# A change to a kernel

A Trainium2 kernel in Tile for eight cores. Each change is traced through the code before it is run; then its result is given, and at the end why.

## The inputs

From the reference program:

~~~python
kernel_name = 'mk_conv_preact_d1_conv_nchw128_cfd58e'
_drawn_inputs = setup_float32
def setup_float32(seed: int = 0):
    np.random.seed(seed)
    _w = jnp.asarray
    def _rec_inputs():
        import jax
        import jax.numpy as jnp
        _gk = jax.random.key(0)
        x = -0.0003929 + 0.9999 * jax.random.normal(jax.random.fold_in(_gk, 1), (2, 128, 256, 256), jnp.float32)
        return x
    x = _rec_inputs()
    def _L0_conv_setup():
        import jax, jax.numpy as jnp
        import numpy as np
        BS = 4
        NH = 8
        DH = 32
        DIN = 128
        DOUT = 128
        H = 256
        W = 256
        B = 2
        key = jax.random.key(0)
        k1, k2, k3 = jax.random.split(key, 3)
        x = jax.random.normal(k1, (B, DIN, H, W), jnp.float32)
        w_in = jax.random.normal(k2, (3 * NH * DH, DIN), jnp.float32) * 0.05
        b_in = jnp.full((3 * NH * DH,), 0.01, jnp.float32)
        w_out = jax.random.normal(k3, (DOUT, NH * DH), jnp.float32) * 0.05
        b_out = jnp.full((DOUT,), 0.01, jnp.float32)
        d = jnp.abs(jnp.arange(4 * BS, dtype=jnp.float32) - 2 * BS) ** 2.0
        vals = 1.0 / 16.0 * (d[:, None] + d[None, :]).reshape(-1)
        pce = jnp.tile(vals[None, :], (NH, 1)).astype(jnp.float32)
        return {'x': x, 'w_in': w_in, 'b_in': b_in, 'w_out': w_out, 'b_out': b_out, 'pce': pce}
    _L0_conv_all = _L0_conv_setup()
    _L0_conv_in = {k: v for k, v in _L0_conv_all.items() if k in ('w_in', 'b_in', 'w_out', 'b_out', 'pce', )}
    del _L0_conv_all
    return {
        "x": x,
        "L0_conv_w_in": _L0_conv_in["w_in"],
        "L0_conv_b_in": _L0_conv_in["b_in"],
        "L0_conv_w_out": _L0_conv_in["w_out"],
        "L0_conv_b_out": _L0_conv_in["b_out"],
        "L0_conv_pce": _L0_conv_in["pce"],
    }
def setup_float32(seed=0):
    import zlib
    import numpy as np
    out = dict(_drawn_inputs(seed))
    spreads = {'L0_conv_b_in': (0.009999999776482582, 0.2), 'L0_conv_b_out': (0.009999999776482582, 0.2)}
    factors = {}
    for name, (base, spread) in spreads.items():
        noise = np.random.default_rng([zlib.crc32(name.encode()), seed]).standard_normal(out[name].shape)
        drawn = base * np.exp(spread * noise) if base else spread * noise
        out[name] = jnp.asarray(drawn.astype(out[name].dtype))
    for name, factor in factors.items():
        out[name] = (out[name] * factor).astype(out[name].dtype)
    return out
def setup_inputs():
    return {k: jnp.asarray(v).astype(jnp.bfloat16) for k, v in setup_float32(0).items()}
~~~

## The kernel

This version passes the check below.

~~~python
import numpy as np
import ml_dtypes
import concourse.bass as bass
from concourse import mybir
from concourse.replica_groups import get_cc_xor_peer_info
BF = mybir.dt.bfloat16
F32 = mybir.dt.float32
ACT = mybir.ActivationFunctionType
ALU = mybir.AluOpType
AX = mybir.AxisListType
NBF = ml_dtypes.bfloat16
POOL = mybir.EngineType.Pool
def input_shard_spec():
    return {}
def tables():
    ident = np.eye(128, dtype=np.float32)
    ones = np.zeros((128, 32), np.float32)
    for p in range(128):
        ones[p, p // 16] = 1.0
    sel = np.zeros((128, 2, 128), np.float32)
    for s in range(4):
        for a in range(8):
            sel[32 * s + a, a // 4, 32 * (a % 4):32 * (a % 4) + 32] = 1.0
    grp = np.zeros((128, 128), np.float32)
    for p in range(128):
        grp[p, 4 * (p // 4):4 * (p // 4) + 4] = 1.0
    valid = np.full((1, 264, 264), -1e30, np.float32)
    valid[:, 4:260, 4:260] = 0.0
    core = np.zeros((8, 128, 16), np.float32)
    for r in range(8):
        core[r, :, 8] = float(r != 0)
        core[r, :, 9] = float(r != 7)
    return ident, ones, sel, grp, core, valid
def slow_path(tc, ins, out, xpad, vmap, cbf, grp_d):
    nc = tc.nc
    x, w_in, b_in = ins["x"], ins["L0_conv_w_in"], ins["L0_conv_b_in"]
    w_out, b_out, pce = ins["L0_conv_w_out"], ins["L0_conv_b_out"], ins["L0_conv_pce"]
    QS = 1.0 / float(np.sqrt(32.0))
    with (
        tc.sbuf_pool(name="slowsb", bufs=1) as cp,
        tc.psum_pool(name="slowps", bufs=1) as pp,
    ):
        wraw = cp.tile([128, 6, 128], BF, name="s_wraw")
        nc.sync.dma_start(out=wraw[:], in_=w_in[:, :].rearrange("(n p) c -> p n c", p=128))
        woraw = cp.tile([128, 256], BF, name="s_woraw")
        nc.sync.dma_start(out=woraw[:], in_=w_out[:, :])
        cb = cp.tile([128, 416], BF, name="s_cb")
        nc.sync.dma_start(out=cb[:], in_=cbf[:, :])
        ident = cb[:, 0:128]
        grp = cp.tile([128, 128], F32, name="s_grp")
        nc.sync.dma_start(out=grp[:], in_=grp_d[0, :, 16:144])
        bb = cp.tile([128, 8], BF, name="s_bb")
        nc.sync.dma_start(out=bb[:, 0:6].unsqueeze(2), in_=b_in[:].rearrange("(n p o) -> p n o", p=128, o=1))
        nc.sync.dma_start(out=bb[:, 6:7], in_=b_out[:].rearrange("(p o) -> p o", o=1))
        raw = cp.tile([128, 192], BF, name="s_raw")
        nc.vector.memset(raw[:], 0.0)
        for qr in range(4):
            for qc in range(4):
                p0 = 4 * qr + qc
                src = bass.AP(pce.tensor if hasattr(pce, "tensor") else pce, 68 - 16 * qc - qr, [[256, 8], [1, 188]])
                nc.sync.dma_start(out=raw[p0:128:16, 0:188], in_=src)
        nb = cp.tile([128, 12, 12], F32, name="s_nb")
        nc.vector.tensor_scalar(
            nb[:], raw[:].rearrange("p (c r) -> p r c", r=16)[:, 0:12, :], -1.0, None, op0=ALU.mult
        )
        zt = cp.tile([128, 1056], BF, name="s_zt")
        nc.vector.memset(zt[:], 0.0)
        onerow = cp.tile([128, 128], BF, name="s_one")
        nc.vector.memset(onerow[:], 1.0)
        qbd = cp.tile([128, 2, 128], BF, name="s_qbd")
        nc.vector.memset(qbd[:], 0.0)
        wT = cp.tile([128, 8, 128], BF, name="s_wT")
        for i in range(8):
            tp = pp.tile([128, 128], BF, tag="s_a", name=f"s_tp{i}")
            nc.tensor.transpose(tp[:], wraw[:, i, :] if i < 6 else woraw[:, 128 * (i - 6):128 * (i - 5)], ident)
            nc.vector.tensor_copy(wT[:, i, :], tp[:])
        for b in range(2):
            xp = xpad[b]
            nc.sync.dma_start(out=xp[:, 4:260, 4:260], in_=x[b, :, :, :])
            for r in (0, 260):
                nc.sync.dma_start(out=xp[:, r:r + 4, :], in_=zt[:].rearrange("p (a b) -> p a b", a=4))
                nc.sync.dma_start(out=xp[:, 4:260, r:r + 4], in_=zt[:, 0:1024].rearrange("p (a b) -> p a b", b=4))
            bst = cp.tile([128, 128, 6], F32, tag="s_bst", name=f"s_bst{b}")
            for q in range(8):
                xc = cp.tile([128, 32, 256], BF, tag="s_xc", name=f"s_xc{b}_{q}")
                nc.sync.dma_start(out=xc[:], in_=x[b, :, 32 * q:32 * q + 32, :])
                for k in range(16):
                    nc.vector.bn_stats(bst[:, 16 * q + k, :], xc[:, 2 * k:2 * k + 2, :].rearrange("p a b -> p (a b)"))
            mv = cp.tile([128, 2], F32, tag="s_mv", name=f"s_mv{b}")
            nc.vector.bn_aggr(mv[:], bst[:].rearrange("p a b -> p (a b)"))
            sq = cp.tile([128, 1], F32, tag="s_sq", name=f"s_sq{b}")
            nc.vector.tensor_tensor(sq[:], mv[:, 0:1], mv[:, 0:1], op=ALU.mult)
            nc.vector.tensor_tensor(mv[:, 1:2], mv[:, 1:2], sq[:], op=ALU.add)
            gp = pp.tile([128, 2], F32, tag="s_a", name=f"s_gp{b}")
            nc.tensor.matmul(gp[:], grp[:], mv[:], start=True, stop=True)
            gm = cp.tile([128, 2], F32, tag="s_gm", name=f"s_gm{b}")
            nc.vector.tensor_scalar(gm[:], gp[:], 0.25, None, op0=ALU.mult)
            nc.vector.tensor_tensor(sq[:], gm[:, 0:1], gm[:, 0:1], op=ALU.mult)
            nc.vector.tensor_tensor(gm[:, 1:2], gm[:, 1:2], sq[:], op=ALU.subtract)
            nc.vector.tensor_scalar(gm[:, 1:2], gm[:, 1:2], 0.0, 1e-5, op0=ALU.max, op1=ALU.add)
            rs = cp.tile([128, 1], F32, tag="s_rs", name=f"s_rs{b}")
            nc.scalar.activation(rs[:], gm[:, 1:2], ACT.Ln)
            nc.scalar.activation(rs[:], rs[:], ACT.Exp, scale=-0.5)
            mh = cp.tile([128, 2], BF, tag="s_mh", name=f"s_mh{b}")
            nc.vector.tensor_copy(mh[:, 0:1], gm[:, 0:1])
            nc.vector.tensor_tensor(mh[:, 1:2], gm[:, 0:1], mh[:, 0:1], op=ALU.subtract)
            wS = cp.tile([128, 6, 128], BF, tag="s_wS", name=f"s_wS{b}")
            nc.vector.tensor_scalar(wS[:, 0:2, :], wT[:, 0:2, :], rs[:], QS, op0=ALU.mult, op1=ALU.mult)
            nc.vector.tensor_scalar(wS[:, 2:6, :], wT[:, 2:6, :], rs[:], None, op0=ALU.mult)
            bqv = cp.tile([128, 4], F32, tag="s_bqv", name=f"s_bqv{b}")
            for i, (wi, sc) in enumerate([(0, QS), (1, QS), (4, 1.0), (5, 1.0)]):
                nc.vector.tensor_scalar(bqv[:, i:i + 1], bb[:, wi:wi + 1], sc, None, op0=ALU.mult)
                bp = pp.tile([128, 2], F32, tag="s_a", name=f"s_bp{b}{i}")
                nc.tensor.matmul(bp[:], wS[:, wi, :], mh[:], start=True, stop=True)
                for k in range(2):
                    nc.vector.tensor_tensor(bqv[:, i:i + 1], bqv[:, i:i + 1], bp[:, k:k + 1], op=ALU.subtract)
            bvb = cp.tile([128, 2], BF, tag="s_bvb", name=f"s_bvb{b}")
            nc.vector.tensor_copy(bvb[:], bqv[:, 2:4])
            yb = pp.tile([128, 1], F32, tag="s_a", name=f"s_yb{b}")
            for hg in range(2):
                nc.tensor.matmul(yb[:], wT[:, 6 + hg, :], bvb[:, hg:hg + 1], start=hg == 0, stop=hg == 1)
            bo = cp.tile([128, 1], F32, tag="s_bo", name=f"s_bo{b}")
            nc.vector.tensor_tensor(bo[:], yb[:], bb[:, 6:7], op=ALU.add)
            with tc.For_i(0, 256, 4) as i:
                with tc.For_i(0, 256, 4) as j:
                    xw = cp.tile([128, 12, 12], BF, tag="s_xw", name=f"s_xw{b}")
                    nc.sync.dma_start(out=xw[:], in_=xp[:, bass.ds(i, 12), bass.ds(j, 12)])
                    vm = cp.tile([128, 12, 12], BF, tag="s_vm", name=f"s_vm{b}")
                    nc.sync.dma_start(out=vm[0:1], in_=vmap[0:1, bass.ds(i, 12), bass.ds(j, 12)])
                    xf = xw[:].rearrange("p a b -> p (a b)")
                    xq = xw[:, 4:8, 4:8]
                    kp = pp.tile([128, 2, 144], F32, tag="s_k", name=f"s_kp{b}")
                    qp = pp.tile([128, 2, 16], F32, tag="s_a", name=f"s_qp{b}")
                    for hg in range(2):
                        nc.tensor.matmul(kp[:, hg], wS[:, 2 + hg, :], xf, start=True, stop=True)
                        nc.tensor.matmul(qp[:, hg].rearrange("p (a b) -> p a b", a=4), wS[:, hg, :], xq, start=True, stop=True)
                    kw = cp.tile([128, 2, 144], BF, tag="s_kw", name=f"s_kw{b}")
                    nc.vector.tensor_copy(kw[:], kp[:])
                    for h in range(8):
                        hg, a = divmod(h, 4)
                        pr = slice(32 * a, 32 * a + 32)
                        nc.vector.tensor_scalar(
                            qbd[pr, hg, 16 * h:16 * h + 16], qp[pr, hg, :], bqv[pr, hg:hg + 1], None, op0=ALU.add
                        )
                    sc = pp.tile([128, 144], F32, tag="s_s", name=f"s_sc{b}")
                    nc.tensor.matmul(sc[:], qbd[:, 0, :], kw[:, 0, :], start=True, stop=False)
                    nc.tensor.matmul(sc[:], qbd[:, 1, :], kw[:, 1, :], start=False, stop=False)
                    nc.tensor.matmul(
                        sc[:], onerow[0:1, :], vm[0:1].rearrange("p a b -> p (a b)"), start=False, stop=True
                    )
                    s = cp.tile([128, 144], F32, tag="s_sb", name=f"s_sb{b}")
                    nc.vector.tensor_tensor(s[:], sc[:], nb[:].rearrange("p a b -> p (a b)"), op=ALU.add)
                    mx = cp.tile([128, 2], F32, tag="s_mx", name=f"s_mx{b}")
                    nc.vector.tensor_reduce(mx[:, 0:1], s[:], axis=AX.X, op=ALU.max)
                    nc.vector.tensor_scalar(s[:], s[:], mx[:, 0:1], None, op0=ALU.subtract)
                    p_ = cp.tile([128, 144], F32, tag="s_p", name=f"s_p{b}")
                    nc.scalar.activation(p_[:], s[:], ACT.Exp, accum_out=mx[:, 1:2])
                    nc.vector.reciprocal(mx[:, 1:2], mx[:, 1:2])
                    pb = cp.tile([128, 144], BF, tag="s_pb", name=f"s_pb{b}")
                    nc.vector.tensor_scalar(pb[:], p_[:], mx[:, 1:2], None, op0=ALU.mult)
                    t1 = pp.tile([128, 2, 128], BF, tag="s_t", name=f"s_t{b}")
                    nc.tensor.transpose(t1[:, 0, :], pb[:, 0:128], ident)
                    nc.tensor.transpose(t1[0:16, 1, :], pb[:, 128:144], ident)
                    pT = cp.tile([128, 2, 128], BF, tag="s_pT", name=f"s_pT{b}")
                    nc.vector.tensor_copy(pT[:, 0, :], t1[:, 0, :])
                    nc.vector.tensor_copy(pT[0:16, 1, :], t1[0:16, 1, :])
                    vp = pp.tile([128, 2, 256], F32, tag="s_v", name=f"s_vp{b}")
                    wv = wS[:, 4:6, :].rearrange("p a b -> p (a b)")
                    nc.tensor.matmul(vp[:, 0, :], xf[:, 0:128], wv, start=True, stop=True)
                    nc.tensor.matmul(vp[0:16, 1, :], xf[:, 128:144], wv, start=True, stop=True)
                    vw = cp.tile([128, 2, 256], BF, tag="s_vw", name=f"s_vw{b}")
                    nc.scalar.activation(vw[:, 0, :], vp[:, 0, :], ACT.Copy)
                    nc.scalar.activation(vw[0:16, 1, :], vp[0:16, 1, :], ACT.Copy)
                    op = pp.tile([128, 2, 64], F32, tag="s_o", name=f"s_o{b}")
                    for hg in range(2):
                        f = slice(128 * hg, 128 * hg + 128)
                        c = slice(64 * hg, 64 * hg + 64)
                        nc.tensor.matmul(op[:, hg], vw[:, 0, f], pT[:, 0, c], start=True, stop=False)
                        nc.tensor.matmul(op[:, hg], vw[0:16, 1, f], pT[0:16, 1, c], start=False, stop=True)
                    on = cp.tile([128, 2, 16], BF, tag="s_on", name=f"s_on{b}")
                    for a in range(4):
                        pr = slice(32 * a, 32 * a + 32)
                        nc.vector.tensor_copy(on[pr, :, :], op[pr, :, 16 * a:16 * a + 16])
                    y = pp.tile([128, 4, 4], F32, tag="s_y", name=f"s_y{b}")
                    for hg in range(2):
                        nc.tensor.matmul(
                            y[:].rearrange("p a b -> p (a b)"), wT[:, 6 + hg, :], on[:, hg, :], start=hg == 0, stop=hg == 1
                        )
                    yo = cp.tile([128, 4, 4], BF, tag="s_yo", name=f"s_yo{b}")
                    nc.vector.scalar_tensor_tensor(yo[:], y[:], bo[:], xq, op0=ALU.add, op1=ALU.add)
                    nc.sync.dma_start(out=out[b, :, bass.ds(i, 4), bass.ds(j, 4)], in_=yo[:])
def kernel(tc, ins, outs):
    nc = tc.nc
    x, out = ins["x"], outs[0]
    w_in, b_in = ins["L0_conv_w_in"], ins["L0_conv_b_in"]
    w_out, b_out, pce = ins["L0_conv_w_out"], ins["L0_conv_b_out"], ins["L0_conv_pce"]
    ident_np, ones_np, sel_np, grp_np, core_np, valid_np = tables()
    cbf = nc.inline_tensor(np.concatenate([ident_np, ones_np, sel_np.reshape(128, 256)], 1).astype(NBF), name="cbf")
    core_d = nc.inline_tensor(np.concatenate([core_np, np.broadcast_to(grp_np, (8, 128, 128))], 2), name="core_tab")
    vmap = nc.inline_tensor(valid_np.astype(NBF), name="vmap")
    xpad = [nc.dram_tensor(f"xpad{b}", [128, 264, 264], BF) for b in range(2)]
    land = [nc.dram_tensor(f"landing{i}", [128, 256, 256], BF) for i in range(2)]
    QS = 1.0 / float(np.sqrt(32.0))
    turn = [0]
    def bank():
        turn[0] += 1
        return f"m{turn[0] % 3}"
    keep = tc.sbuf_pool(name="keep", bufs=1)
    verdict = keep.__enter__().tile([1, 1], mybir.dt.int32, name="verdict")
    with (
        tc.sbuf_pool(name="const", bufs=1) as cp,
        tc.sbuf_pool(name="work", bufs=2) as wp,
        tc.psum_pool(name="ps", bufs=1) as pp,
        tc.tile_pool(name="vd", bufs=3, space=bass.MemoryType.DRAM) as dp,
    ):
        nc.scalar.preload_act_table_set("natural_log_exp_and_others")
        SP, PE, AC, DV = (mybir.EngineType.SP, mybir.EngineType.PE, mybir.EngineType.Activation, mybir.EngineType.DVE)
        order = tc.manual_schedule(engines={PE, AC, DV, POOL, SP})
        order.__enter__()
        wraw = cp.tile([128, 6, 128], BF, name="wraw")
        nc.scalar.dma_start(out=wraw[:], in_=w_in[:, :].rearrange("(n p) c -> p n c", p=128))
        woraw = cp.tile([128, 256], BF, name="woraw")
        nc.scalar.dma_start(out=woraw[:], in_=w_out[:, :])
        cb = cp.tile([128, 416], BF, name="cb")
        nc.scalar.dma_start(out=cb[:], in_=cbf[:, :])
        ident, ones, sel = cb[:, 0:128], cb[:, 128:160], cb[:, 160:416].rearrange("p (g d) -> p g d", g=2)
        bb = cp.tile([128, 8], BF, name="bb")
        nc.gpsimd.dma_start(out=bb[:, 0:6].unsqueeze(2), in_=b_in[:].rearrange("(n p o) -> p n o", p=128, o=1))
        nc.gpsimd.dma_start(out=bb[:, 6:7], in_=b_out[:].rearrange("(p o) -> p o", o=1))
        pt = cp.tile([128, 205], BF, name="pt")
        for wa in range(4):
            src = bass.AP(pce.tensor if hasattr(pce, "tensor") else pce, 16 * wa, [[256, 8], [1, 4], [1, 205]])
            nc.gpsimd.dma_start(out=pt[wa:128:4, :], in_=src)
        pid = nc.sync.partition_id()
        xb = [cp.tile([128, 256, 40], BF, name=f"xb{b}") for b in range(2)]
        xv = [t[:, :, :] for t in xb]
        xrow = x.rearrange("b c h w -> b c (h w)")
        def xload(b, row, n):
            nc.sync.dma_start(
                out=xv[b][:, row:row + n, :],
                in_=xrow[b, :, bass.ds(32 * pid + (256 * row - 4), 256 * n)].rearrange("c (h w) -> c h w", w=256)[:, :, 0:40],
            )
        def xload_ends(b):
            for c, n, src in ((4, 32, 32 * pid), (0, 4, 4 * ((63 * pid) // 8)), (36, 4, 4 * (63 - (63 * (7 - pid)) // 8))):
                nc.sync.dma_start(out=xv[b][:, 0:256:255, c:c + n], in_=x[b, :, 0:256:255, bass.ds(src, n)])
        NKB, NVB = 3, 4
        kbd = [cp.tile([128, 2, 40, 4, 16], BF, name=f"kbd{i}") for i in range(NKB)]
        vbd = [cp.tile([128, 40, 128], BF, name=f"vbd{i}") for i in range(NVB)]
        SH = [(0, 2560), (2560, 2560), (5120, 2048), (7168, 1024)]
        spare = [kbd[2][:].rearrange("p g j h k -> p (g j h k)"), vbd[3][:].rearrange("p a b -> p (a b)")]
        share = [spare[q // 2][:, (SH[q][0] % 5120):(SH[q][0] % 5120) + SH[q][1]] for q in range(4)]
        for q in range(4):
            nc.sync.dma_start(out=share[q], in_=xrow[0, :, bass.ds(8192 * pid + SH[q][0], SH[q][1])])
        xload(0, 1, 31)
        xload(0, 32, 32)
        xload_ends(0)
        coret = cp.tile([128, 144], F32, name="coret")
        nc.sync.dma_start(out=coret[:].unsqueeze(1), in_=core_d[bass.ds(pid, 1), :, :].rearrange("a p f -> p a f"))
        corec, grp = coret[:, 0:16], coret[:, 16:144]
        nc.vector.memset(kbd[0][:], 0.0)
        nc.vector.memset(kbd[1][:], 0.0)
        nc.gpsimd.memset(vbd[0][:], 0.0)
        nc.gpsimd.memset(vbd[1][:], 0.0)
        wT = cp.tile([128, 6, 128], BF, name="wT")
        woT = cp.tile([128, 2, 128], BF, name="woT")
        for i in range(8):
            tp = pp.tile([128, 128], BF, tag=bank(), name=f"tp{i}")
            src = wraw[:, i, :] if i < 6 else woraw[:, 128 * (i - 6):128 * (i - 5)]
            nc.tensor.transpose(tp[:], src, ident)
            nc.scalar.activation(wT[:, i, :] if i < 6 else woT[:, i - 6, :], tp[:], ACT.Copy)
        bst = cp.tile([128, 16, 6], F32, name="bst")
        def stat(b, k):
            nc.vector.bn_stats(bst[:, k, :], xv[b][:, 16 * k:16 * k + 16, 4:36])
        def moments(mine, n=16):
            nc.vector.bn_aggr(mine[:], bst[:, 0:n].rearrange("p a b -> p (a b)"))
            nc.vector.tensor_tensor(msq[:], mine[:, 0:1], mine[:, 0:1], op=ALU.mult)
            nc.vector.tensor_tensor(mine[:, 1:2], mine[:, 1:2], msq[:], op=ALU.add)
        asum = cp.tile([128, 2, 6], F32, name="asum")
        junk = wp.tile([128, 512], BF, tag="stg", name="junk")
        nd = na = 0
        for q in range(4):
            for k in range(SH[q][1] // 512):
                part = share[q][:, 512 * k:512 * k + 512]
                if k < (2, 2, 1, 1)[q]:
                    nc.scalar.activation(junk[:], part, ACT.Identity, accum_out=asum[:, 0, na:na + 1])
                    nc.scalar.activation(junk[:], part, ACT.Square, accum_out=asum[:, 1, na:na + 1])
                    na += 1
                else:
                    nc.vector.bn_stats(bst[:, nd, :], part)
                    nd += 1
        ept = cp.tile([128, 205], BF, name="ept")
        nc.scalar.activation(ept[:], pt[:], ACT.Exp, scale=-1.0)
        def warm(k):
            wt = pp.tile([128, 2, 512], F32, tag="s", name="warm")
            for _ in range(k):
                nc.tensor.matmul(wt[:, 0, :], wT[:, 0, :], kbd[0][:].rearrange("p g j h k -> p (g j h k)")[:, 0:512], start=True, stop=True)
        warm(36)
        mine = [cp.tile([128, 2], F32, name=f"mine{b}") for b in range(2)]
        every = [cp.tile([128, 8, 2], F32, name=f"every{b}") for b in range(2)]
        msq = cp.tile([128, 1], F32, name="msq")
        moments(mine[0], 10)
        adev = cp.tile([128, 2], F32, name="adev")
        nc.vector.tensor_reduce(adev[:], asum[:], axis=AX.X, op=ALU.add)
        nc.vector.tensor_scalar(adev[:], adev[:], 1.0 / 8192.0, None, op0=ALU.mult)
        nc.vector.scalar_tensor_tensor(mine[0][:], mine[0][:], 5120.0 / 8192.0, adev[:], op0=ALU.mult, op1=ALU.add)
        with tc.collective(replica_groups=[list(range(8))], shared_outs=[every[0][:]], sems=1) as cc:
            cc.remote_dma_broadcast_einops(every[0][:], mine[0][:], remote_sem=cc.sems[0], repeat="R p f -> S p R f")
            nc.gpsimd.memset(xv[0][:, 64, 0:1], 0.0)
            cc.wait_inc(cc.sems[0], 16, acquire=[every[0][:]])
        for row, n in ((64, 32), (96, 32), (128, 64), (192, 63)):
            xload(0, row, n)
        t2 = cp.tile([128, 3, 3, 4, 4], BF, name="t2")
        ev = ept[:]
        for u in range(3):
            src = bass.AP(ev.tensor, ev.offset + 76 - 4 * u, [list(ev.ap[0]), [64, 3], [-16, 4], [-1, 4]])
            nc.gpsimd.tensor_copy(t2[:, u], src)
        eb = cp.tile([128, 3, 3, 8, 16], BF, name="eb")
        CG = [1, 2, 0]
        for g in range(3):
            for dh in range(3):
                r0 = (CG[g] - dh) % 3
                n = len(range(r0, 8, 3))
                nc.gpsimd.tensor_copy(
                    eb[:, g, :, r0:8:3, :],
                    t2[:, :, dh].rearrange("p u a w -> p u (a w)").unsqueeze(2).to_broadcast([128, 3, n, 16]),
                )
        for k, row in enumerate((0, 7)):
            nc.gpsimd.tensor_scalar(eb[:, 2, :, row, :], eb[:, 2, :, row, :], corec[:, 8 + k:9 + k], None, op0=ALU.mult)
        nc.gpsimd.memset(kbd[2][:], 0.0)
        nc.gpsimd.memset(vbd[2][:], 0.0)
        wl = [(0, QS), (1, QS), (4, 1.0), (5, 1.0)]
        bqvs = [cp.tile([128, 4], F32, name=f"bqv{b}") for b in range(2)]
        wSs = [cp.tile([128, 6, 128], BF, name=f"wS{b}") for b in range(2)]
        mbs = [cp.tile([128, 2], BF, name=f"mb{b}") for b in range(2)]
        bos = [cp.tile([128, 1], F32, name=f"bo{b}") for b in range(2)]
        for b in range(2):
            for i, (wi, sc) in enumerate(wl):
                nc.vector.tensor_scalar(bqvs[b][:, i:i + 1], bb[:, wi:wi + 1], sc, None, op0=ALU.mult)
        st = cp.tile([128, 2], F32, name="st")
        mv = cp.tile([128, 2], F32, name="mv")
        var = cp.tile([128, 1], F32, name="var")
        sd = cp.tile([128, 1], F32, name="sd")
        rs = cp.tile([128, 1], F32, name="rs")
        bvb = cp.tile([128, 2], BF, name="bvb")
        def scale_stats(b):
            nc.vector.tensor_reduce(st[:], every[b][:].rearrange("p r f -> p f r"), axis=AX.X, op=ALU.add)
            gp = pp.tile([128, 2], F32, tag=bank(), name=f"gp{b}")
            nc.tensor.matmul(gp[:], grp, st[:], start=True, stop=True)
            nc.vector.tensor_scalar(mv[:], gp[:], 1.0 / 32.0, None, op0=ALU.mult)
            if b == 0:
                warm(8)
        def scale_weights(b):
            nc.vector.tensor_tensor(var[:], mv[:, 0:1], mv[:, 0:1], op=ALU.mult)
            nc.vector.tensor_tensor(var[:], mv[:, 1:2], var[:], op=ALU.subtract)
            nc.vector.tensor_scalar(var[:], var[:], 0.0, 1e-5, op0=ALU.max, op1=ALU.add)
            nc.vector.tensor_copy(mbs[b][:, 0:1], mv[:, 0:1])
            nc.vector.tensor_tensor(mbs[b][:, 1:2], mv[:, 0:1], mbs[b][:, 0:1], op=ALU.subtract)
            nc.scalar.activation(sd[:], var[:], ACT.Ln)
            nc.scalar.activation(rs[:], sd[:], ACT.Exp, scale=-0.5)
            nc.vector.tensor_scalar(wSs[b][:, 4:6, :], wT[:, 4:6, :], rs[:], None, op0=ALU.mult)
            nc.vector.tensor_scalar(wSs[b][:, 0:2, :], wT[:, 0:2, :], rs[:], QS, op0=ALU.mult, op1=ALU.mult)
            nc.vector.tensor_scalar(wSs[b][:, 2:4, :], wT[:, 2:4, :], rs[:], None, op0=ALU.mult)
        pgood = cp.tile([128, 2], F32, name="pgood")
        psq = cp.tile([128, 205], F32, name="psq")
        nc.vector.tensor_tensor(psq[:], pt[:], pt[:], op=ALU.mult)
        nc.vector.tensor_reduce(pgood[:, 1:2], psq[:], axis=AX.X, op=ALU.max)
        nc.vector.tensor_scalar(pgood[:, 0:1], pgood[:, 1:2], 400.0, None, op0=ALU.is_le)
        def biases(b, part):
            bqv = bqvs[b]
            for i in part:
                bp = pp.tile([128, 2], F32, tag=bank(), name=f"bp{b}{i}")
                nc.tensor.matmul(bp[:], wSs[b][:, wl[i][0], :], mbs[b][:], start=True, stop=True)
                for k in range(2):
                    nc.vector.tensor_tensor(bqv[:, i:i + 1], bqv[:, i:i + 1], bp[:, k:k + 1], op=ALU.subtract)
        def round_bias(b):
            nc.vector.tensor_copy(bvb[:], bqvs[b][:, 2:4])
        def out_bias(b):
            yb = pp.tile([128, 1], F32, tag=bank(), name=f"yb{b}")
            for hg in range(2):
                nc.tensor.matmul(yb[:], woT[:, hg, :], bvb[:, hg:hg + 1], start=hg == 0, stop=hg == 1)
            nc.vector.tensor_tensor(bos[b][:], yb[:], bb[:, 6:7], op=ALU.add)
        scale_stats(0)
        scale_weights(0)
        qr = cp.tile([128, 2, 16, 128], BF, name="qr")
        vd = [nc.dram_tensor(f"vd{b}", [64, 10, 16, 256], BF) for b in range(2)]
        wvs = [w[:, 4:6, :].rearrange("p a b -> p (a b)") for w in wSs]
        def mt(name):
            return pp.tile([128, 512], F32, tag=bank(), name=name)
        kns = {}
        def kpart(n, hg, a, eng=None, ceng=None):
            b, t = divmod(n, 16)
            if n not in kns:
                kns[n] = wp.tile([128, 2, 4, 160], BF, tag="kn", name=f"kn{n}")
            kn = kns[n]
            ps = mt(f"kp{n}_{hg}{a}")
            for jj in range(2):
                c0 = 16 * t + 8 * a + 4 * jj
                nc.tensor.matmul(
                    ps[:, 160 * jj:160 * jj + 160].rearrange("p (i h w) -> p h i w", w=4, h=4),
                    wSs[b][:, 2 + hg, :],
                    xv[b][:, c0:c0 + 4, :].rearrange("p h (i w) -> p h i w", w=4),
                    start=True, stop=True,
                )
            dst = kn[:, hg, 2 * a:2 * a + 2].rearrange("p j k -> p (j k)")
            if eng == "act":
                nc.scalar.activation(dst, ps[:, 0:320], ACT.Copy)
            else:
                nc.vector.tensor_copy(dst, ps[:, 0:320])
            if a == 1:
                kb = kbd[n % NKB]
                for h in range(4):
                    (ceng or nc.gpsimd).tensor_copy(
                        kb[32 * h:32 * h + 32, hg, :, h, :],
                        kn[32 * h:32 * h + 32, hg].rearrange("p j (i k) -> p (j i) k", k=16),
                    )
        def qproj(n):
            b, t = divmod(n, 16)
            s0 = 4 * (n % 4)
            for hg in range(2):
                ps = mt(f"qp{n}_{hg}")
                nc.tensor.matmul(
                    ps[:].rearrange("p (j w h) -> p j w h", j=4, h=4), wSs[b][:, hg, :],
                    xv[b][:, 16 * t:16 * t + 16, 4:36].rearrange("p (j h) w -> p j w h", h=4),
                    start=True, stop=True,
                )
                nc.scalar.activation(qr[:, hg, s0:s0 + 4, :].rearrange("p j k -> p (j k)"), ps[:], ACT.Identity, bias=bqvs[b][:, hg:hg + 1])
        vns = {}
        def vpart(b, i, half, a, eng="dve"):
            if a == 0:
                vns[(b, i, half)] = wp.tile([128, 4, 256], BF, tag="vn", bufs=3, name=f"vn{b}_{i}_{half}")
            vn = vns[(b, i, half)]
            ps = mt(f"vp{b}_{i}_{half}{a}")
            for k in range(2):
                nc.tensor.matmul(
                    ps[:, 256 * k:256 * k + 256],
                    xv[b][:, 128 * half:128 * half + 128, 4 * i + 2 * a + k],
                    wvs[b], start=True, stop=True,
                )
            dst = vn[:, 2 * a:2 * a + 2].rearrange("p a b -> p (a b)")
            if eng == "act":
                nc.scalar.activation(dst, ps[:], ACT.Copy)
            else:
                nc.vector.tensor_copy(dst, ps[:])
            if a == 1:
                vwrite(b, i, half, vn[:])
        def vwrite(b, i, half, vn):
            nc.sync.dma_start(
                out=vd[b][32 * half:32 * half + 32, i, :, :].rearrange("j (h w) f -> j h (w f)", w=4),
                in_=vn.rearrange("p w f -> p (w f)"),
            )
        vst = {}
        def vramp(i):
            if i < 5:
                vn = wp.tile([128, 4, 256], BF, tag="p", bufs=10, name=f"vn{i}_r")[:]
            elif i < 9:
                if i % 2:
                    vst[i // 2] = wp.tile([128, 2, 4, 256], BF, tag="stg", name=f"vst{i}")
                vn = vst[(i - 1) // 2 if i % 2 == 0 else i // 2][:, (i - 1) % 2]
            else:
                vn = wp.tile([128, 4, 256], BF, tag="vn", bufs=3, name=f"vn{i}_r")[:]
            dst = vn.rearrange("p a b -> p (a b)")
            def mms(out, ks):
                for z, k in enumerate(ks):
                    nc.tensor.matmul(out[:, 256 * z:256 * z + 256], xv[0][:, 0:128, 4 * i + k], wvs[0], start=True, stop=True)
            for z in range(2):
                ps = mt(f"vr{i}_{z}")
                mms(ps, (2 * z, 2 * z + 1))
                if z:
                    nc.scalar.activation(dst[:, 512:1024], ps[:], ACT.Copy)
                else:
                    nc.vector.tensor_copy(dst[:, 512 * z:512 * z + 512], ps[:])
            vwrite(0, i, 0, vn)
        def vload(n, two=False):
            b, t = divmod(n, 16)
            vb = vbd[n % NVB]
            for a in range(8):
                (nc.scalar if two and a % 2 else nc.sync).dma_start(
                    out=vb[16 * a:16 * a + 16, :, 32 * (a % 4):32 * (a % 4) + 32],
                    in_=vd[b][4 * t:4 * t + 4, :, :, 32 * a:32 * a + 32].rearrange("j i k f -> k (j i) f"),
                )
        GS0 = 22
        pu = {}
        gs = {}
        pend = []
        late = []
        def flush_mult():
            while pend:
                pend.pop(0)()
        def score_col(b, j):
            psa = pp.tile([128, 2, 512], F32, tag="s", name=f"sc{b}_{j}")
            psb = pp.tile([128, 512], F32, tag="sb", name=f"sd{b}_{j}")
            pt_ = wp.tile([128, 3, 3, 128], BF, tag="p", bufs=10, name=f"p{b}_{j}")
            n = 16 * b + j // 4
            u0, u1 = (1 if j == 0 else 0), (2 if j == 63 else 3)
            cols = []
            lo, hi = j - 1 + u0, j - 1 + u1
            while lo < hi:
                e = min(hi, (lo // 16 + 1) * 16)
                cols.append((lo, e))
                lo = e
            for g in range(3):
                for i in range(CG[g], 10, 3):
                    r0, r1 = max(0, i - 2), min(7, i) + 1
                    for lo, e in cols:
                        ua = lo - (j - 1)
                        for hg in range(2):
                            nc.tensor.matmul(
                                (psa[:, g] if g < 2 else psb[:])[64 * hg:64 * hg + 64, 0:384].rearrange("p (u k) -> p u k", u=3)[:, ua:ua + e - lo, 16 * r0:16 * r1],
                                kbd[n % NKB][:, hg, (j % 4) * 10 + i, :, :].rearrange("p h k -> p (h k)"),
                                qr[:, hg, lo % 16:lo % 16 + e - lo, 16 * r0:16 * r1],
                                start=True, stop=True,
                            )
            pv = pt_[:, :, u0:u1, :].rearrange("p s u k -> p s (u k)")
            ev_ = eb[:, :, u0:u1].rearrange("p s u r k -> p s (u r k)")
            nc.scalar.activation(pv[:, 0:2], psa[:, :, 128 * u0:128 * u1], ACT.Exp)
            nc.scalar.activation(pv[:, 2], psb[:, 128 * u0:128 * u1], ACT.Exp)
            flush_mult()
            pend.append(lambda: nc.vector.tensor_tensor(pv, pv, ev_, op=ALU.mult))
            pu[(b, j)] = pt_
            if b == 1 and 4 * (GS0 - 16) - 1 <= j <= 4 * 14 + 3:
                gt = wp.tile([128, 3, 128], BF, tag="gs", bufs=8, name=f"gs{b}_{j}")
                gs[(b, j)] = gt
                def add():
                    nc.vector.tensor_tensor(gt[:, u0:u1], pt_[:, 0, u0:u1], pt_[:, 1, u0:u1], op=ALU.add)
                    nc.vector.tensor_tensor(gt[:, u0:u1], gt[:, u0:u1], pt_[:, 2, u0:u1], op=ALU.add)
                pend.append(lambda: late.append(add))
        def pslot(b, j, g):
            return pu[(b, j)], g
        ssb = {}
        Rs = {}
        def sums(n):
            flush_mult()
            b, t = divmod(n, 16)
            ss = mt(f"ss{n}")
            A = [[(2, g), (5, g)] for g in range(3)]
            B = [[(3, g), (0, g)] for g in range(3)]
            C = [[(1, g), (4, g)] for g in range(3)]
            base = (A if t < 15 else B) + [C[0]]
            rest = (B if t < 15 else A) + C[1:]
            lists = [list(z) for z in base]
            for k, z in enumerate(rest):
                lists[k % 4] += z
            lists = [[(jj, g) for jj, g in z if 0 <= 4 * t - 1 + jj < 64] for z in lists]
            rows = 128
            if GS0 <= n < 31:
                lists = [[(2, -1), (5, 0)], [(3, -1), (0, -1), (5, 1)], [(1, -1), (4, -1), (5, 2)], []]
                rows = 96
            for k in range(max(map(len, lists))):
                for s in range(4):
                    if k >= len(lists[s]):
                        continue
                    jj, g = lists[s][k]
                    j = 4 * t - 1 + jj
                    c0, c1 = max(4 * t, j - 1), min(4 * t + 3, j + 1) + 1
                    u0 = c0 - (j - 1)
                    src = gs[(b, j)][:] if g < 0 else pu[(b, j)][:, g]
                    nc.tensor.matmul(
                        ss[32 * s:32 * s + 32, 128 * (c0 - 4 * t):128 * (c1 - 4 * t)],
                        ones,
                        src[:, u0:u0 + c1 - c0, :].rearrange("p u k -> p (u k)"),
                        start=k == 0, stop=k == len(lists[s]) - 1, skip_group_check=True,
                    )
            ssb[n] = wp.tile([128, 512], BF, tag="ssb", name=f"ssb{n}")
            nc.scalar.activation(ssb[n][0:rows], ss[0:rows], ACT.Copy, accum_out=acc[0:rows, 0, n:n + 1])
        Ls = {}
        def sumb(n):
            rows = 96 if GS0 <= n < 31 else 128
            Ls[n] = wp.tile([128, 2, 512], F32, tag="L", bufs=1, name=f"L{n}")
            for hg in range(2):
                sp = mt(f"sp{n}_{hg}")
                nc.tensor.matmul(sp[:], sel[0:rows, hg, :], ssb[n][0:rows], start=True, stop=True)
                nc.scalar.activation(Ls[n][:, hg], sp[:], ACT.Ln)
        def recip(n):
            Rs[n] = wp.tile([128, 2, 512], BF, tag="R", bufs=2, name=f"R{n}")
            nc.scalar.activation(Rs[n][:], Ls[n][:], ACT.Exp, scale=-1.0, accum_out=acc[:, 1, n:n + 1])
        Os = {}
        Ons = {}
        def avpart(n, jj):
            b, t = divmod(n, 16)
            j = 4 * t - 1 + jj
            if not 0 <= j < 64:
                return
            first, last = (0 if t else 1), (5 if t < 15 else 4)
            if jj == first:
                Os[n] = pp.tile([128, 2, 512], F32, tag="O", bufs=1, name=f"O{n}")
            Ov = Os[n][:].rearrange("p g (j k) -> p g j k", j=4)
            for i in range(10):
                g = CG.index(i % 3)
                c0, c1 = max(4 * t, j - 1), min(4 * t + 3, j + 1) + 1
                r0, r1 = max(0, i - 2), min(7, i) + 1
                p_, sl = pslot(b, j, g)
                u0 = c0 - (j - 1)
                vb = vbd[(16 * b + j // 4) % NVB]
                for hg in range(2):
                    nc.tensor.matmul(
                        Ov[:, hg, c0 - 4 * t:c1 - 4 * t, 16 * r0:16 * r1],
                        vb[64 * hg:64 * hg + 64, (j % 4) * 10 + i, :],
                        p_[64 * hg:64 * hg + 64, sl, u0:u0 + c1 - c0, 16 * r0:16 * r1],
                        start=jj == first and i == 0, stop=jj == last and i == 9, skip_group_check=True,
                    )
            if jj == last:
                flush_mult()
            for z in ((0, 1) if n == 31 else (2,)) if jj == last else ():
                f = slice(0, 512) if z == 2 else slice(256 * z, 256 * z + 256)
                if z != 1:
                    Ons[n] = wp.tile([128, 2, 512], BF, tag="On", name=f"On{n}")
                nc.vector.tensor_tensor(Ons[n][:, :, f], Os[n][:, :, f], Rs[n][:, :, f], op=ALU.mult)
        stg = {}
        sizes = [4, 4, 2, 2, 2, 2, 2, 2] + [1] * 11 + [0.5] * 2
        first_of = [sum(sizes[:k]) for k in range(len(sizes))]
        def piece(n):
            gi = max(k for k in range(len(sizes)) if first_of[k] <= n)
            return gi, int(n - first_of[gi]), sizes[gi]
        def place(gi):
            row, rn = int(16 * first_of[gi]), int(16 * sizes[gi])
            return row // 256, row % 256, rn
        copied = [0]
        def ready(n):
            gi, _, w = piece(copied[0])
            return copied[0] < 32 and first_of[gi] + w <= n - 1
        def copy_next():
            gi, q, w = piece(copied[0])
            copy(gi, q, q + min(w, 1))
            copied[0] += min(w, 1)
        def yout(n):
            t = int(n)
            b, t = divmod(t, 16)
            r0, rn = (0, 16) if n < 31 else (int(16 * (n - 31)), 8)
            y = mt(f"y{n}")
            for hg in range(2):
                nc.tensor.matmul(
                    y[:, 0:32 * rn].rearrange("p (j h w) -> p j h w", j=rn // 4, h=4), woT[:, hg, :],
                    Ons[int(n)][:, hg, 32 * r0:32 * (r0 + rn)].rearrange("p (j w h) -> p j h w", j=rn // 4, h=4),
                    start=hg == 0, stop=hg == 1,
                )
            gi, q, w = piece(n)
            if q == 0:
                stg[gi] = wp.tile([128, int(16 * w), 32], BF, tag="stg" if w > 1 else "stgs", bufs=2 if w > 1 else 5, name=f"stg{gi}")
            nc.vector.scalar_tensor_tensor(
                stg[gi][:, 16 * q:16 * q + rn, :], y[:, 0:32 * rn].rearrange("p (h w) -> p h w", w=32), bos[b][:],
                xv[b][:, 16 * t + r0:16 * t + r0 + rn, 4:36], op0=ALU.add, op1=ALU.add,
            )
        def peer(arm):
            return get_cc_xor_peer_info(arm.logical, arm.logical % 8, node_id_4=arm.node_id_4)
        acc = cp.tile([128, 2, 32], F32, name="acc")
        flags = cp.tile([128, 8], F32, name="flags")
        myflag = cp.tile([128, 1], F32, name="myflag")
        nc.gpsimd.memset(flags[:], 1.0)
        nc.gpsimd.memset(acc[:], 0.0)
        with tc.collective(
            replica_groups=[list(range(8))],
            shared_outs=[l[:, :, :] for l in land] + [every[1][:], flags[:]], sems=len(sizes) + 2,
        ) as cc:
            def fan_in(arm):
                return sum(
                    bin(get_cc_xor_peer_info(arm.logical + k, k, node_id_4=arm.node_id_4).peer_dma_mask).count("1")
                    for k in range(1, 8)
                )
            def send(gi):
                b, h, n = place(gi)
                for arm in tc.SwitchCoreId([POOL, SP], n=128):
                    r = arm.logical % 8
                    if r == 0:
                        nc.sync.dma_start(out=land[b][:, h:h + n, 0:32], in_=stg[gi][:])
                        cc.wait_inc(cc.sems[gi], fan_in(arm), acquire=[land[b][:, h:h + n, 32:256]])
                    else:
                        pi = peer(arm)
                        cc.remote_dma(
                            land[b][:, h:h + n, 32 * r:32 * r + 32], stg[gi][:], remote_sem=cc.sems[gi],
                            pid=pi.peer_pid, routing_id=pi.peer_routing_id, dma_engine_mask=pi.peer_dma_mask,
                        )
            def copy(gi, k0, k1):
                b, h, n = place(gi)
                for arm in tc.SwitchCoreId([SP], n=128):
                    if arm.logical % 8 == 0:
                        nc.sync.dma_start(
                            out=out[b, :, h + int(16 * k0):h + int(16 * k1), :], in_=land[b][:, h + int(16 * k0):h + int(16 * k1), :]
                        )
            def send_flag():
                good = cp.tile([128, 2, 32], F32, name="good")
                nc.vector.tensor_scalar(good[:], acc[:], 1e12, None, op0=ALU.is_lt)
                nc.vector.tensor_reduce(myflag[:], good[:].rearrange("p a b -> p (a b)"), axis=AX.X, op=ALU.min)
                for arm in tc.SwitchCoreId([POOL], n=128):
                    r = arm.logical % 8
                    if r == 0:
                        nc.gpsimd.tensor_copy(flags[:, 0:1], myflag[:])
                        cc.wait_inc(cc.sems[-1], fan_in(arm), acquire=[flags[:]])
                    else:
                        pi = peer(arm)
                        cc.remote_dma(
                            flags[:, r:r + 1], myflag[:], remote_sem=cc.sems[-1],
                            pid=pi.peer_pid, routing_id=pi.peer_routing_id, dma_engine_mask=pi.peer_dma_mask,
                        )
            def units(n):
                if n > 31:
                    return []
                b, t = divmod(n, 16)
                return [(b, j) for j in range(0 if t == 0 else 4 * t + 1, min(4 * t + 4, 63) + 1)]
            if True:
                todo = [(0, i, 1) for i in range(10)] + [(1, i, h) for h in range(2) for i in range(10)]
                def kq(n, ceng):
                    qproj(n)
                    for hg in range(2):
                        for a in range(2):
                            kpart(n, hg, a, "act" if a else "dve", ceng)
                biases(0, (0, 1))
                kq(0, nc.vector)
                for i in range(3):
                    vramp(i)
                score_col(0, 0)
                kq(1, nc.gpsimd)
                for i in range(3, 6):
                    vramp(i)
                score_col(0, 1)
                for i in range(6, 8):
                    vramp(i)
                score_col(0, 2)
                for i in range(8, 10):
                    vramp(i)
                for k in range(3):
                    vload(k)
                score_col(0, 3)
                score_col(0, 4)
                kq(2, nc.gpsimd)
                nc.gpsimd.memset(vbd[3][:], 0.0)
                for n in range(32):
                    us = units(n + 1)
                    if n == 0:
                        for row, k in ((1, 63), (64, 64)):
                            xload(1, row, k)
                        xload_ends(1)
                    if n == 1:
                        for row, k in ((128, 64), (192, 63)):
                            xload(1, row, k)
                    c = {2: (0, 3), 3: (3, 7), 4: (7, 9), 5: (9, 12), 6: (12, 16)}.get(n)
                    bns = list(range(*c)) if c else []
                    if n == 7:
                        moments(mine[1])
                        cc.remote_dma_broadcast_einops(every[1][:], mine[1][:], remote_sem=cc.sems[-2], repeat="R p f -> S p R f")
                        cc.wait_inc(cc.sems[-2], 16, acquire=[every[1][:]])
                    nv = (2, 2, 1, 1, 2, 2, 0, 0, 2, 2, 2, 2, 1, 1, 1, 1, 1, 1, 1, 1, 2, 2)[n] if n < 22 else 0
                    vs = [todo.pop(0) for _ in range(min(nv, len(todo)))]
                    pk = n + 3 < 32
                    K = [(lambda hg=hg, a=a: kpart(n + 3, hg, a)) if pk else None for hg in range(2) for a in range(2)]
                    V = [(lambda v=v, a=a: vpart(*v, a, "act" if a and n < 6 else "dve")) for v in vs for a in range(2)]
                    V += [None] * (4 - len(V))
                    A = [(lambda jj=jj: avpart(n, jj)) if n >= 0 else None for jj in range(6)]
                    on = n >= 0
                    extra = {}
                    if n == 0:
                        extra = {1: [lambda: biases(0, (2, 3))], 2: [lambda: round_bias(0)]}
                    if n == 1:
                        extra = {1: [lambda: out_bias(0)]}
                    if n == 7:
                        extra = {2: [lambda: scale_stats(1)], 3: [lambda: scale_weights(1)]}
                    if 8 <= n <= 11:
                        extra = {1: [lambda: biases(1, (n - 8,))]}
                    if n == 14:
                        extra = {0: [lambda: round_bias(1)], 1: [lambda: out_bias(1)]}
                    Q = [lambda: qproj(n + 3)] if pk else []
                    AV = [[a] if a else [] for a in A]
                    KP = [[k] if k else [] for k in K]
                    VP = [[v] if v else [] for v in V]
                    SM = [lambda: sums(n)]
                    SB = [lambda: sumb(n)]
                    YO = [lambda: yout(n - 1)] if n >= 1 else []
                    RC = [lambda: recip(n)]
                    H0 = [lambda: (yout(31), send(len(sizes) - 2))] if n == 31 else []
                    periods = [
                        KP[0] + KP[1] + SM,
                        VP[2] + VP[3] + AV[0] + AV[1] + AV[2],
                        KP[2] + YO + SB + RC,
                        KP[3] + VP[0] + VP[1] + AV[3] + Q + AV[4] + AV[5],
                    ]
                    ky = 2 if n < 31 else 0
                    if n in (29, 30):
                        periods = [
                            KP[0] + KP[1] + SM,
                            SB + AV[0] + AV[1] + AV[2] + RC,
                            YO,
                            KP[3] + VP[0] + VP[1] + AV[3] + AV[4] + AV[5] + Q,
                        ]
                    if n == 31:
                        periods = [SM + AV[0] + YO, SB + RC, AV[1] + AV[2] + AV[3] + AV[4], H0]
                    if len(us) == 5:
                        score_col(*us.pop(0))
                    for k, fills in enumerate(periods):
                        if k < len(us):
                            score_col(*us[k])
                        for f in fills + extra.get(k, []):
                            f()
                        if k >= 2:
                            for add in late[:2]:
                                add()
                            del late[:2]
                        if bns:
                            stat(1, bns.pop(0))
                        if k == 0 and n == 30:
                            copy_next()
                        if k == ky:
                            if n >= 1:
                                gi, q, w = piece(n - 1)
                                if q == w - 1:
                                    send(gi)
                            for _ in range(2 if n in (16, 22, 23) else 1):
                                if n != 30 and ready(n):
                                    copy_next()
                    if n >= 0 and n + 3 < 32:
                        vload(n + 3)
                yout(31.5)
                send(len(sizes) - 1)
                while copied[0] < 32:
                    copy_next()
                send_flag()
        mv4 = cp.tile([128, 4], F32, name="mv4")
        nc.vector.tensor_reduce(mv4[:, 0:1], flags[:], axis=AX.X, op=ALU.min)
        nc.vector.tensor_tensor(mv4[:, 0:1], mv4[:, 0:1], pgood[:, 0:1], op=ALU.min)
        nc.vector.memset(mv4[:, 1:2], 1.0)
        cnt = pp.tile([1, 1], F32, tag=bank(), name="cnt")
        nc.tensor.matmul(cnt[:], mv4[:, 0:1], mv4[:, 1:2], start=True, stop=True)
        nc.vector.tensor_copy(verdict[:], cnt[:])
        order.__exit__(None, None, None)
    ok = nc.values_load(verdict[0:1, 0:1], min_val=0, max_val=128)
    with tc.If(ok < 128):
        slow_path(tc, ins, out, xpad, vmap, cbf, core_d)
    keep.__exit__(None, None, None)
~~~

## The check

Each version is built for the chip and then run in the instruction-level simulator with its race detector on. The run must end, and the outputs must be finite and agree with the reference within bounds. A version can fail by a data race, a semaphore race, a deadlock, NaN or inf, wrong values, a read of memory that it has not written, or a refusal by the build. The simulator fills memory that was never written with NaN and refuses most reads of bytes that still belong to an earlier tile. Tile gives a tile its slot at its first write; tiles of one tag take their slots in the order in which the code first writes them, while other ready work may be reordered; a deadlock over slots is found when the kernel is built. The race detector takes semaphore waits and drains, with what follows from them, as order. Queue order serves between TensorE's matmuls and transposes, except in the row-tile case below; on another engine it does not order a compute instruction's write after an earlier compute instruction's read, whatever the distance. It also counts as data races, when nothing orders them, two engines on one PSUM bank and 32-partition quadrant, reads included; two matmuls from different row tiles of one tiling mode into one bank and quadrant; and two Pool instructions in which different Q7 cores both read or both write the same 16 partitions, the cores being counted from each operand's start partition. A wait on an engine's compute instruction covers its earlier compute instructions. Most reads of SBUF or PSUM bytes last written under another tensor's name are refused, padding included.

## Change 1, to the kernel above

~~~diff
--- before.py
+++ after.py
@@ -517,13 +517,16 @@
             flush_mult()
             pend.append(lambda: nc.vector.tensor_tensor(pv, pv, ev_, op=ALU.mult))
             pu[(b, j)] = pt_
-            if b == 1 and 4 * (GS0 - 16) - 1 <= j <= 4 * 14 + 3:
+            if b == 1 and 4 * (GS0 - 16) - 1 <= j <= 4 * 13 + 3:
                 gt = wp.tile([128, 3, 128], BF, tag="gs", bufs=8, name=f"gs{b}_{j}")
                 gs[(b, j)] = gt
                 def add():
                     nc.vector.tensor_tensor(gt[:, u0:u1], pt_[:, 0, u0:u1], pt_[:, 1, u0:u1], op=ALU.add)
                     nc.vector.tensor_tensor(gt[:, u0:u1], gt[:, u0:u1], pt_[:, 2, u0:u1], op=ALU.add)
                 pend.append(lambda: late.append(add))
+        def gadds():
+            while late:
+                late.pop(0)()
         def pslot(b, j, g):
             return pu[(b, j)], g
         ssb = {}
@@ -542,8 +545,8 @@
                 lists[k % 4] += z
             lists = [[(jj, g) for jj, g in z if 0 <= 4 * t - 1 + jj < 64] for z in lists]
             rows = 128
-            if GS0 <= n < 31:
-                lists = [[(2, -1), (5, 0)], [(3, -1), (0, -1), (5, 1)], [(1, -1), (4, -1), (5, 2)], []]
+            if GS0 <= n < 30:
+                lists = [[(2, -1), (5, 0)], [(3, -1), (0, -1), (5, 1)], [(1, -1), (5, 2), (4, -1)], []]
                 rows = 96
             for k in range(max(map(len, lists))):
                 for s in range(4):
@@ -564,7 +567,7 @@
             nc.scalar.activation(ssb[n][0:rows], ss[0:rows], ACT.Copy, accum_out=acc[0:rows, 0, n:n + 1])
         Ls = {}
         def sumb(n):
-            rows = 96 if GS0 <= n < 31 else 128
+            rows = 96 if GS0 <= n < 30 else 128
             Ls[n] = wp.tile([128, 2, 512], F32, tag="L", bufs=1, name=f"L{n}")
             for hg in range(2):
                 sp = mt(f"sp{n}_{hg}")
@@ -770,7 +773,7 @@
                         KP[0] + KP[1] + SM,
                         VP[2] + VP[3] + AV[0] + AV[1] + AV[2],
                         KP[2] + YO + SB + RC,
-                        KP[3] + VP[0] + VP[1] + AV[3] + Q + AV[4] + AV[5],
+                        KP[3] + VP[0] + VP[1] + AV[3] + [gadds] + Q + AV[4] + AV[5],
                     ]
                     ky = 2 if n < 31 else 0
                     if n in (29, 30):
@@ -789,10 +792,8 @@
                             score_col(*us[k])
                         for f in fills + extra.get(k, []):
                             f()
-                        if k >= 2:
-                            for add in late[:2]:
-                                add()
-                            del late[:2]
+                        if k == 2:
+                            gadds()
                         if bns:
                             stat(1, bns.pop(0))
                         if k == 0 and n == 30:
~~~

### Trace

1. The hunks in order.
   - `score_col`: the bound for creating a `gs` tile drops from `4 * 14 + 3` to `4 * 13 + 3`. This touches pool tag `gs` (bufs=8, bf16 [128,3,128]).
   - New helper `gadds()` drains `late` completely.
   - `sums`: the reduced lists apply for `GS0 <= n < 30`, and the third list becomes `[(1,-1),(5,2),(4,-1)]`. This touches the `ss` bank, quadrant 2.
   - `sumb`: `rows = 96` only for n < 30.
   - Ordinary `periods[3]`: `[gadds]` stands between AV[3] and Q.
   - Loop tail: two adds after each k >= 2 become one full drain at k == 2.

2. Which `gs` tiles exist and which are read? The first bound is `4 * (GS0 - 16) - 1` = 23 and the last is now 55, so tiles run j = 23..55. Reads come from `sums(n)` for n = 22..29, t = 6..13, at jj = 0..4 with j = 4t-1+jj.
   - n = 22 reads 23..27.
   - n = 25 (t = 9) reads 35..39.
   - n = 29 (t = 13) reads 51..55, and jj = 5 is j = 56, read from `pu`.
   - n = 30 (t = 14) would need 55..59, but now takes the full lists, which contain no g = -1.

   Every key in `gs` that is looked up exists.

3. Is every `gs` tile written before `sums` reads it? At iteration n (t = n-16), `units(n + 1)` gives j = 4t+5..4t+8, one per period. Each `score_col` runs `flush_mult()` just before it appends its own multiply, so a column's multiply and its `late.append` run at the next flush.
   - In iteration n-1 the columns are 4t+1..4t+4. Column 4t+1 is flushed at period 1 and 4t+2 at period 2; both are added by `if k == 2: gadds()`.
   - Column 4t+3 is scored in period 2 and flushed by the score of 4t+4 in period 3, which precedes the fills. The `[gadds]` entry after AV[3] then writes it.
   - Column 4t+4 is flushed at the latest by the `flush_mult()` in the last `avpart`, which follows that entry, so its add waits in `late` until k == 2 of iteration n.

   `sums(n)` needs `gs` 4t-1..4t+3, and takes 4t+4 from `pu`. All five adds are traced before it. Column 4t+4 becomes jj = 1 of `sums(n+1)`, after the k == 2 drain of iteration n. Closed for the general trip.

4. The first trip: j = 23 is scored at n = 20 (t = 4, columns 21..24), period 2, flushed in period 3 and added there. j = 24 is added at n = 21, k == 2; 25 and 26 likewise; 27 in period 3 of n = 21. `sums(22)` finds 23..27.
   The last trip matters because n = 29 and 30 replace `periods` with lists that lack `gadds`. Iteration n = 28 (t = 12) scores 53..56 under the ordinary periods: 55 in period 2, flushed by the score of 56, added in period 3. `sums(29)` in the next period 0 finds 51..55. From 56 on nothing is appended to `late`, so the missing entry at n = 29 has nothing to drain.

5. Can the earlier or bunched adds wait on a `gs` slot for ever? Tile j takes the slot of j-8. The add of 4t+3 at n-1 period 3 needs 4t-5 free. That column's last reader is jj = 0 of `sums(n-1)`, issued in period 0 of the same iteration. The add of 4t+2 needs 4t-6, last read as jj = 3 of `sums(n-2)`. The add of 4t+4 at n, k == 2 needs 4t-4, which is jj = 1 of `sums(n-1)`. Every reader is earlier in program order. First writes stay in j order because `late` is FIFO. No cycle.

6. Does the later add hold a `p` slot too long? Column 4t+4 is added at iteration n, k == 2, and its slot in tag `p` (bufs=10) is next wanted by 4t+14, scored at iteration n+2. At the end, `sums(30)` now reads p of 55..60 in all three groups. The last ten p tiles are 54..63, so nothing overwrites 55..60, and `avpart(30)` keeps reading them afterwards in any case.

7. The multiplies for p 55..60 before `sums(30)`: 60 is scored in period 3 of n = 29. The `flush_mult()` in the last `avpart` of n = 29 flushes what is left, and `sums` itself opens with `flush_mult()`. All groups of `pu` are therefore multiplied by `eb` first.

8. Is the reordered third list legal in PSUM? With start on k == 0:
   - jj = 1 (j = 4t) writes columns 0 and 1 and clears the bits of the bank in quadrant 2.
   - (5,2), j = 4t+4, gives c0 = 4t+3, u0 = 0, and writes column 3 on clear bits: an overwrite.
   - (4,-1), j = 4t+3, gives c0 = 4t+2 and covers columns 2 and 3: column 2 overwritten, column 3 accumulated.

   The Trainium skill, PSUM, states that a matmul without `first_mm` adds where the bit is set and overwrites where it is clear, element by element. Column 3 thus gets both terms. The other lists start afresh in quadrants 0 and 1, and `first_mm` clears only quadrants written, so they do not disturb this group. `skip_group_check=True` stays, and stop falls on the last entry.

9. Is the total still right? For n < 30, columns j = 4t-1..4t+4 each appear once: 2, 3, 0, 1, 4 as group sums and 5 as three separate groups. Columns 0..3 are written in all three quadrants (s0: 0–2, 3; s1: 1–3, 0, 3; s2: 0–1, 3, 2–3), so the 96-row read of `ss` finds no unwritten element.

10. n = 30 with the full lists: t = 14 < 15, so the base is A plus `C[0]`, four lists. First entries are jj = 2 for three lists and jj = 1 for the fourth; second entries jj = 5 and jj = 4 complete columns 0..3 in every quadrant. `rest` adds B and `C[1:]`, giving all 18 (jj, g) pairs. No j falls outside 0..63 (55..60).
    `ssb[30][0:128]` is fully written by ScalarE, and `acc[0:128, 0, 30:31]` stays in shape. `sumb(30)` also uses 128 rows, and `sel` has its ones at `32 * s + a` for all four s, so the two row counts agree.

11. Could different engines meet unordered? The adds remain VectorE `tensor_tensor` on SBUF bf16 with both inputs starting at partition 0, so the two-quadrant hang condition is not met. The second add reads `gt` from the first on the same engine, a dependency visible through the tiles, for which Tile emits the semaphore. TensorE reads of `gt` and later slot reuse are tracked likewise. `ss` rotates through `bank()`, with the number of `mt` calls unchanged, so bank pairing is as before. No collective semaphore or `send` position moves.

12. Names: `late` is a list built before `score_col`, `gadds` is defined in the same scope before the loop, and each `add` closes over its own call's `gt`, `pt_`, `u0`, `u1`. For b = 0 or early n, `late` is empty and the call does nothing. No tile grows.

13. Weighing. No fault was found. The riskiest new access is `sums(n)` reading `gs` of column 4t+3, now dependent on the `[gadds]` entry in period 3. It closes because the score of 4t+4 runs `flush_mult()` before the fills, and n = 28, the last iteration that needs the entry, still uses the ordinary periods. The second risk, the mixed overwrite and accumulate in quadrant 2, is closed by the per-column written bits. The forecast is that the version passes.

Verdict before the run: it passes the check (chance of passing: 93 in 100).

### Result

The version passed the check.

## Why change 1 passed

A near version read memory that it had not written, or went out of bounds:

~~~text
concourse.bass_interp.WorkerFailure: Worker process crashed during simulation: 2 (exit code 1), 3 (exit code 1), 4 (exit code 1), 5 (exit code 1), 6 (exit code 1), 7 (exit code 1), 8 (exit code 1)
Worker 2 raised RuntimeError: Attempt to read data for sbuf tensor gs1_59_12922 (id: 421) accessed memory that's potentially conflicting with
- gs1_53_12322 (line 521, id: 400)
(The other workers' errors are in this exception's `raised`, and on stderr.)
~~~

From that version to this one:

~~~diff
--- before.py
+++ after.py
@@ -518,5 +518,5 @@
             pend.append(lambda: nc.vector.tensor_tensor(pv, pv, ev_, op=ALU.mult))
             pu[(b, j)] = pt_
-            if b == 1 and 4 * (GS0 - 16) - 1 <= j <= 4 * 14 + 3:
+            if b == 1 and 4 * (GS0 - 16) - 1 <= j <= 4 * 13 + 3:
                 gt = wp.tile([128, 3, 128], BF, tag="gs", bufs=8, name=f"gs{b}_{j}")
                 gs[(b, j)] = gt
@@ -546,5 +546,5 @@
             lists = [[(jj, g) for jj, g in z if 0 <= 4 * t - 1 + jj < 64] for z in lists]
             rows = 128
-            if GS0 <= n < 31:
+            if GS0 <= n < 30:
                 lists = [[(2, -1), (5, 0)], [(3, -1), (0, -1), (5, 1)], [(1, -1), (5, 2), (4, -1)], []]
                 rows = 96
@@ -568,5 +568,5 @@
         Ls = {}
         def sumb(n):
-            rows = 96 if GS0 <= n < 31 else 128
+            rows = 96 if GS0 <= n < 30 else 128
             Ls[n] = wp.tile([128, 2, 512], F32, tag="L", bufs=1, name=f"L{n}")
             for hg in range(2):
~~~

The delicate point is that every `gs` tile must be added before `sums(n)` reads it. Column 4t+3 (t = n - 16) is scored in period 2 of iteration n-1 and flushed by the next `score_col` in period 3, after the `if k == 2` drain. Only `[gadds]` in the ordinary last period can then write it in time.

The lists for n = 29 and 30 lack that entry. In the near version, `GS0 <= n < 31` made `sums(30)` read group sums of 55..59. Columns 57 and 58 were added at k == 2 of n = 29. Column 59 was flushed in period 3, so its add came only at k == 2 of n = 30, after `sums(30)` in period 0. That is the very tile the message names: a read of `gs1_59`, potentially conflicting with `gs1_53`.

Here `4 * 13 + 3` stops the tiles at 55 and `GS0 <= n < 30` gives `sums(30)` the full `pu` lists. Column 55 is added in period 3 of n = 28, which still uses the ordinary periods.

The deciding rule comes from the check and the code: a tile must be written before it is read. In the near version the code's emission order puts the add of column 59 after its read; here every add precedes its read.

The trace in hindsight. The forecast was right. Step 4 decided it by tracing column 55 to n = 28 and noticing that n = 29 and 30 lack `gadds`.

Step 3 has one false detail: "Column 4t+1 is flushed at period 1". It is flushed in period 0, because `sums` in that period's fills opens with `flush_mult()`; its add still comes at k == 2.

Step 5's "Tile j takes the slot of j-8" was an assumption. The near version's message sets 59 against 53, six apart, so that pairing is not shown. The readers it lists do precede the writes. The slot doubt is settled by the build, where a deadlock over slots is found; the pass settles the mixed overwrite and accumulate of step 8 for the simulator only; the chip was not run.

To carry over. When deferred writes are drained at a named place in a loop, check iterations that replace the loop's schedule: the last reader must be fed by an iteration that still contains the drain.
